# A change to a kernel

A Trainium2 kernel in raw Bass. Each change is traced through the code before it is run; then its result is given, and at the end why.

## The inputs

The reference program's inputs, by name, type and shape:

~~~text
x: float32 [4, 512, 512]
ctx_2048: float32 [4, 1601, 512]
L0_attn_Wi: float32 [512, 512]
L0_attn_Wf: float32 [512, 512]
L0_attn_Wg: float32 [512, 512]
L0_attn_Wo: float32 [512, 512]
L0_attn_gnorm_w: float32 [512]
L0_xattn_Wq: float32 [512, 512]
L0_xattn_Wk: float32 [512, 512]
L0_xattn_Wv: float32 [512, 512]
L0_ffn_w_ln1: float32 [512]
L0_ffn_wq: float32 [512, 512]
L0_ffn_bq: float32 [512]
L0_ffn_wk: float32 [512, 512]
L0_ffn_bk: float32 [512]
L0_ffn_wv: float32 [512, 512]
L0_ffn_bv: float32 [512]
L0_ffn_wo: float32 [512, 512]
L0_ffn_w_ln2: float32 [512]
L0_ffn_w_router: float32 [512, 8]
L0_ffn_w_gate_e: float32 [8, 512, 352]
L0_ffn_w_up_e: float32 [8, 512, 352]
L0_ffn_w_down_e: float32 [8, 352, 512]
L0_ffn_w_sh_gate: float32 [512, 1408]
L0_ffn_w_sh_up: float32 [512, 1408]
L0_ffn_w_sh_down: float32 [1408, 512]
L0_ffn_w_sh_eg: float32 [512, 1]
~~~

## The kernel

This version passes the check below. Parts that the changes do not touch are left out, as marked.

~~~python
import math
from contextlib import ExitStack
import numpy as np
import concourse.bass as bass
from concourse import mybir
F32 = mybir.dt.float32
F32R = mybir.dt.float32r
BF16 = mybir.dt.bfloat16
ALU = mybir.AluOpType
ACT = mybir.ActivationFunctionType
AX_X = mybir.AxisListType.X
P = 128
B, T, H = 4, 512, 512
KC = H // P
TT = T // P
N = 512
# ... lines 17 to 24 left out
SH, SD = 16, 32
# ... lines 26 to 32 left out
    def __init__(self, eng, sem, base=0):
        self.eng, self.sem, self.base, self.n = eng, sem, base, 0
# ... lines 35 to 49 left out
    def sb(self, name, shape, dt=F32):
        return self.stack.enter_context(self.nc.sbuf_tensor(self.tag + name, shape, dt))
    def banks(self):
        psum = self.stack.enter_context(self.nc.psum_tensor(self.tag + "psum", [P, 8, N], F32))
        return psum, [psum[:, i, :] for i in range(8)]
    def sem(self, *names):
        got = [self.nc.alloc_semaphore(self.tag + n) for n in names]
        self.sems += got
        return got if len(got) > 1 else got[0]
# ... lines 59 to 83 left out
def product3(pe, out, lhs_hi, lhs_lo, rhs_hi, rhs_lo, chunks, first=True, last=True):
    terms = [(a, b) for c in range(chunks) for a, b in ((lhs_hi, rhs_hi), (lhs_hi, rhs_lo), (lhs_lo, rhs_hi))]
    for i, (a, b) in enumerate(terms):
        c = i // 3
        mm = pe.matmul(out, a(c), b(c), start=first and i == 0, stop=last and i == len(terms) - 1)
    return mm
# ... lines 90 to 102 left out
        self.w_hi, self.w_lo = (E.tile(f"c_w{i}", (2 + 2 * i) * U, KC, 2 * H, dt=F32R) for i in range(2))
# ... lines 104 to 106 left out
        self.ms, self.rr = (E.tile(f"c_roots{i}", 16 * U + i * UNIT_BUFS * XH, UNIT_BUFS, XH) for i in range(2))
class LayerNorm:
    STEPS = 3 * TT
    def __init__(self, dve, X, row, tiles, own, s_ve, s_rstd, s_apart, b):
        self.dve, self.X, self.row, self.own, self.b = dve, X, row, own, b
        self.stats, self.mv, self.ve, self.rstd = tiles
        self.s_ve, self.s_rstd, self.s_apart = s_ve, s_rstd, s_apart
    def tile(self, t):
        return one(self.X[:, bass.ds(self.row(t), 1), :])
    def statistics(self, t):
        self.own.done(self.dve.bn_stats(self.stats[:, t, :], self.tile(t)))
# ... lines 118 to 123 left out
    def scale(self, s_each=None, ts=range(TT)):
        self.dve.wait_ge(self.s_rstd, self.b + 1)
        for t in ts:
            xt = self.tile(t)
            ins = self.dve.tensor_scalar(xt, xt, self.mv[:, t, 0:1], self.rstd[:, t:t + 1], ALU.subtract, ALU.mult)
            if s_each is None:
                self.own.done(ins)
            else:
                ins.then_inc(s_each, 1)
        if s_each is None:
            self.own.wait()
# ... lines 135 to 144 left out
        w_hi = [E.tile(f"w_hi{i}", at * U, KC, H, dt=F32R) for i, at in enumerate((0, 2, 4, 10))]
        w_lo = [E.tile(f"w_lo{i}", at * U, KC, H, dt=F32R) for i, at in enumerate((1, 3, 5, 11))]
# ... lines 147 to 150 left out
        ahead = CrossStart(E)
# ... lines 152 to 161 left out
        ones = m.sb("ones", [P, 1])
        half = m.sb("half", [P, XH])
        ms = m.sb("ms", [P, TT])
        rr = m.sb("rr", [P, TT])
        stats = m.sb("stats", [P, TT, 6])
        mv = m.sb("mv", [P, TT, 2])
        ve = m.sb("ve", [P, TT])
        rstd = m.sb("rstd", [P, TT])
# ... lines 170 to 174 left out
        s_const, s_gw, s_X = m.sem("const", "gw", "X")
# ... lines 176 to 178 left out
        s_whi, s_wlo, s_x, s_xhi, s_xlo = m.sem("whi", "wlo", "x", "xhi", "xlo")
        s_gate, s_sig, s_v, s_free, s_o = m.sem("gate", "sig", "v", "free", "o")
        s_og, s_ohi, s_olo, s_acc = m.sem("og", "ohi", "olo", "acc")
        s_y, s_ss, s_z, s_ms, s_r, s_ve, s_rstd = m.sem("y", "ss", "z", "ms", "r", "ve", "rstd")
# ... lines 183 to 233 left out
            def squares(n):
                b, t = divmod(n, KC)
                pool.wait_ge(s_o, n + 1)
                if n:
                    pool.wait_ge(s_acc, n)
                if t == 0:
                    pool.tensor_tensor(sumsq[:, 0, :], o[:, n % 2, :], o[:, n % 2, :], ALU.mult).then_inc(s_acc, 1)
                else:
                    own.done(pool.tensor_tensor(osq[:], o[:, n % 2, :], o[:, n % 2, :], ALU.mult))
                    own.wait()
                    if t == 1 and b:
                        pool.wait_ge(s_ss, b)
                    pool.tensor_tensor(sumsq[:, t % 2, :], sumsq[:, (t - 1) % 2, :], osq[:], ALU.add).then_inc(s_acc, 1)
# ... lines 247 to 425 left out
            def statistics(norm):
                dve.wait_ge(s_z, norm.b * TT + TT)
                for t in range(TT):
                    norm.statistics(t)
                norm.variances()
# ... lines 431 to 539 left out
        self.kind, self.i, self.index, self.nth = kind, i, index, nth
        self.normalise = []
class Timeline:
# ... lines 543 to 547 left out
    NQ = XH // HG
# ... lines 549 to 554 left out
        self.items, self.nths, self.of = [], {"X": TT}, {}
# ... lines 556 to 558 left out
        at = {p.index: p for p in self.items}
# ... lines 560 to 566 left out
        self.normalise = [[] for _ in self.fill]
# ... lines 568 to 570 left out
    def put(self, kind, i):
        nth = self.nths[kind] = self.nths.get(kind, 0) + 1
        self.items.append(Piece(kind, i, len(self.items), nth))
        self.of[kind, i] = self.items[-1]
        return self.items[-1]
# ... lines 576 to 676 left out
        self.ahead = put_at["T", B * self.UPB - 1] + 2
# ... lines 678 to 683 left out
def cross_attention(nc, X, regions, first, begun, ident, d):
    line = Timeline()
    NQ, KU, TILES, UNITS = line.NQ, line.KU, line.TILES, line.UNITS
# ... lines 687 to 690 left out
    kd = nc.dram_tensor("kd", (B * KC * 2 * P, CT * P), F32).ap().rearrange("(b c p r) n -> b c p r n", b=B, c=KC, r=2)
# ... lines 692 to 698 left out
    with ExitStack() as stack:
        m = Memory(nc, stack, "c_")
        R, S, A, Q = regions
        sw_hi, sw_lo, h_hi, h_lo, qk_hi, qk_lo = first
        N = Region(nc, m, "N", 2 * UNIT_BUFS * XH)
        assert (begun.offset, begun.offset + 64 * KC * H) == (R.offset, N.offset)
        w_hi, w_lo, wq_hi, wq_lo = begun.w_hi, begun.w_lo, begun.wq_hi, begun.wq_lo
# ... lines 706 to 714 left out
        at = PB * HG * T
# ... lines 716 to 724 left out
        ms, rr = begun.ms, begun.rr
        half = m.sb("half", [P, XH])
# ... lines 727 to 731 left out
        ss = m.sb("ss", [P, TT])
# ... lines 733 to 739 left out
        ve = m.sb("ve", [P, TT])
        rstd = m.sb("rstd", [P, TT])
        psum, bank = m.banks()
        score_banks = [psum[:, 2 * i:2 * i + 2, :] for i in range(3)]
        o_bank = bank[6]
        bank_of = lambda piece: bank[(piece.index - len(line.prologue)) % 8] if piece.index < len(line.prologue) else bank[7]
        s_apart = m.sem("apart")
        s_const, s_w, s_whi, s_wlo, s_warm = m.sem("const", "w", "whi", "wlo", "warm")
        s_c, s_chi, s_clo = m.sem(*[f"c{i}" for i in range(CB)]), m.sem("chi"), m.sem("clo")
        s_put, s_x, s_t, s_q, s_k, s_v = m.sem("put", "x", "t", "q", "k", "v")
        s_o, s_xo = m.sem("o", "xo")
        s_ms, s_r, s_kn, s_own = m.sem("ms", "r", "kn", "own")
# ... lines 752 to 754 left out
        s_sc, s_ex, s_pv, s_oc = m.sem("sc", "ex", "pv", "oc")
        s_ve, s_rstd, s_norm = m.sem("ve", "rstd", "norm")
        s_stage, s_shi, s_slo, s_small, s_angle = m.sem(*[f"stage{i}" for i in range(3)]), m.sem("shi"), m.sem("slo"), m.sem("small"), m.sem("angle")
        s_ss, s_sms, s_srr, s_xs, s_hhi, s_hlo = m.sem("ss", "sms", "srr", "xs", "hhi", "hlo")
# ... lines 759 to 830 left out
                    if (piece.kind, piece.i) == ("T", line.unit_of("KV", tile)):
# ... lines 832 to 964 left out
            def normalise(unit):
                w = width(unit)
                dve.wait_ge(s_r, unit + 1)
                src = heads(raw[:, unit % RB, 0:w])
                dve.tensor_tensor(src, src, rr[:, unit % RB, 0:w // XD].unsqueeze(2).to_broadcast([P, w // XD, XD]), ALU.mult).then_inc(s_kn, 1)
# ... lines 970 to 1124 left out
        def _(pe):
# ... lines 1126 to 1187 left out
            def scores(u):
                t = u // 2
                q, kt = divmod(t, CT)
                if u % 2 == 0:
                    if q == 0 and kt in line.FIRST:
                        pe.wait_ge(s_first[line.FIRST.index(kt)], 16 * (HG + 1 + (HG // 2 if kt == 0 else 0)))
                    if q == 1 and kt in line.SECOND:
                        pe.wait_ge(s_second[line.SECOND.index(kt)], 16 * (HG + 1 + (HG // 2 if kt == 0 else 0)))
                    if q > 1 and kt == 0:
                        pe.wait_ge(s_quad[q % 2], LOADS * (q // 2))
                if u >= 3:
                    pe.wait_ge(s_ex, u - 2)
                for s in range(2):
                    rows = slice(64 * s, 64 * s + 64)
                    mm = pe.matmul(score_banks[u % 3][:, s, :], kq[rows, q % 2, u % 2, kt * P:(kt + 1) * P], qq[rows, q % 2, u % 2, :], start=True, stop=True)
                mm.then_inc(s_sc, 1)
            def weighted(t):
                q, kt = divmod(t, CT)
                pe.wait_ge(s_ex, 2 * t + 2)
                if t == 0:
                    emptied(line.prologue[-2])
                if kt == 0 and q:
                    pe.wait_ge(s_oc, q)
                for j in range(HG):
                    mm = pe.matmul(o_bank[32 * j:32 * j + VW, :], vq[:, q % 2, kt, j, :], prob[:, t % PB, j, :], start=kt == 0, stop=kt == CT - 1)
                mm.then_inc(s_pv, 1)
# ... lines 1214 to 1230 left out
def first_step(regions):
    R, S, _, Q = regions
    w_hi = [R.tile(f"s_hi{i}", 2 * i * KC * H, KC, H, dt=F32R) for i in range(3)]
    w_lo = [R.tile(f"s_lo{i}", (2 * i + 1) * KC * H, KC, H, dt=F32R) for i in range(3)]
    h_hi, h_lo = (S.tile(f"s_h{i}", i * KC * T, KC, T, dt=F32R) for i in range(2))
    qk_hi, qk_lo = (Q.tile(f"s_qk{i}", i * 4 * T, 2, 2, T, dt=F32R) for i in range(2))
    return w_hi, w_lo, h_hi, h_lo, qk_hi, qk_lo
def experts_input(regions):
    R, _, A, _ = regions
# ... lines 1240 to 1242 left out
def experts_start(regions):
    S = regions[1]
    at = 2 * KC * MI
# ... lines 1246 to 1248 left out
    return S.tile("up_raw", 0, 2, KC, MI), wr, wr_hi, wr_lo, S.tile("logit", at, B * TT, NEXP + 1), S.tile("w2", at + B * TT * (NEXP + 1), KC)
class Item:
# ... lines 1251 to 1297 stand in the diff
    def root(self, kind, b):
        return self.roots.index((kind, b))
    def item(self, kind, n, i):
        nth = self.counts[kind] = self.counts.get(kind, 0) + 1
        if kind == "G" and n >= B - 2:
            bank = i
        elif kind == "R" and n == B - 1:
            bank = HEADS_AT_ONCE
        else:
            bank = 6 + self.spare % 2
            self.spare += 1
        self.items.append(Item(kind, n, i, len(self.items), nth, bank, self.user.get(bank)))
        self.user[bank] = self.items[-1]
        return self.items[-1]
    def find(self, kind, n, i):
        return next(x for x in self.items if (x.kind, x.n, x.i) == (kind, n, i))
def self_attention(nc, X, regions, first, ahead, hx, slots, ident, ident16, d):
    HPC = P // SD
    SCALE = SD ** -0.5
# ... lines 1317 to 1322 stand in the diff
        w_hi, w_lo, h_hi, h_lo, qk_hi, qk_lo = first
        U = Region(nc, m, "U", 8 * KC * MI)
        up_hi, up_lo = (U.tile(f"s_up{i}", i * 4 * KC * MI, 2, 2, KC, MI, dt=F32R) for i in range(2))
        AREA, FULL = 2 * KC * MI, KC * H
        areas = U.tile("s_areas", 0, 4, AREA)
        w_hi, w_lo = w_hi + [U.tile("s_w_hi3", AREA, KC, H, dt=F32R)], w_lo + [U.tile("s_w_lo3", 3 * AREA, KC, H, dt=F32R)]
# ... lines 1329 to 1337 left out
        sin, topx = (areas[:, 2 * i:2 * i + 2, AREA - T // 2:AREA] for i in range(2))
        topx = topx.rearrange("p a (t n) -> p a t n", n=P)
        pT = A.tile("s_pT", 0, 2, HPC, T)
        a_hi, a_lo = (A.tile(f"s_a{i}", (2 * HPC + i * RING) * T, RING, T, dt=F32R) for i in range(2))
        xs = A.tile("s_xs", (2 * HPC + 2 * RING) * T, TT, H)
        wo_raw = pT[:, 1]
# ... lines 1344 to 1356 stand in the diff
        psum, bank = m.banks()
# ... lines 1358 to 1364 stand in the diff
        s_xd, s_uphi, s_uplo = m.sem("xd", "uphi", "uplo")
        s_ss, s_ms, s_r, s_xs, s_put, s_hhi, s_hlo = m.sem("ss", "ms", "r", "xs", "put", "hhi", "hlo")
        s_vs, s_qb, s_tc, s_turned, s_sin, s_rot, s_hi, s_lo = m.sem("vs", "qb", "tc", "turned", "sin", "rot", "hi", "lo")
        s_max, s_top, s_ng, s_st, s_ex, s_pv = m.sem("max", "top", "ng", "st", "ex", "pv")
        s_rec, s_a, s_ahi, s_alo, s_x1, s_x = m.sem("rec", "a", "ahi", "alo", "x1", "x")
        s_in, s_ahead, s_wrhi, s_wr = m.sem("in0", "in1"), m.sem("ahead"), m.sem("wrhi"), m.sem("wr")
        s_ghi, s_glo, s_lt, s_lc = m.sem("ghi", "glo", "lt", "lc")
        s_ve, s_rstd, s_norm = m.sem("ve", "rstd", "norm")
# ... lines 1373 to 1376 left out
        def _(sp):
            sp.dma_start(wo_raw, d["wo"].rearrange("(k p) n -> p k n", p=P)).then_inc(s_w, 16)
            for dst, src in ((bqk[:], d["bqk"]), (sin, d["sin"].rearrange("p (a n) -> p a n", a=2)), (cos, d["cos"]), (w1[:], d["w1"]), (bv[:], d["bv"])):
                sp.dma_start(dst, src).then_inc(s_ld, 16)
            for at in range(0, SLOTS, B * T):
                rows = min(B * T, SLOTS - at)
# ... lines 1383 to 1389 stand in the diff
                        sp.dma_start(x_in[i], hx[i * T:(i + 1) * T].rearrange("(t p) n -> p t n", p=P)).then_inc(s_in[i], 16)
                    sp.wait_ge(s_put, line.find("A", STEPS - 1, 1).index + 1)
                    sp.dma_start(wr, d["wr"].rearrange("(k p) n -> p k n", p=P)).then_inc(s_ahead, 16)
                    sp.dma_start(w2, d["w2"]).then_inc(s_ahead, 16)
                    for j in range(2):
                        rows = d["sup"][j * P:(j + 1) * P].rearrange("p (k n) -> p k n", k=KC)
                        sp.dma_start(up_raw[:, j, :, 0:CHUNKS[0] * P], rows[:, :, 0:CHUNKS[0] * P]).then_inc(s_ahead, 16)
                for t in range(TT):
                    if b == B - 1 and t >= 2:
                        sp.wait_ge(s_xd, t - 1)
                    else:
                        sp.wait_ge(s_xs, line.root("O", b) * TT + t + 1)
# ... lines 1402 to 1404 left out
            sp.wait_ge(s_filled, 16 * -(-SLOTS // (B * T)))
# ... lines 1406 to 1422 stand in the diff
                if r >= 2:
                    pool.wait_ge(s_lo, r - 1)
                pool.tensor_tensor(rot[:, i], qk[:, i], cos, ALU.mult).then_inc(s_tc, 1)
                pool.wait_ge(s_tc, r + 1)
# ... lines 1427 to 1432 stand in the diff
                if n % KC == 2 and n // KC + 1 < B:
# ... lines 1434 to 1440 stand in the diff
                for i in range(2):
                    pool.wait_ge(s_hi, 2 * (n - 2) + i + 1)
# ... lines 1443 to 1449 stand in the diff
        def _(act):
            def squares(kind, b, ts):
                u = line.root(kind, b)
                for t in ts:
                    if u or t:
                        act.wait_ge(s_ss, u * TT + t)
                    if u and t == 0:
                        act.wait_ge(s_ms, u)
                    if (kind, b) == ("H", B - 1):
                        act.wait_ge(s_norm, LayerNorm.STEPS)
                    if kind == "O":
                        act.wait_ge(s_x1, b * TT + t + 1)
                    src = X[:, b * TT + t] if kind == "H" else xs[:, t]
                    act.activation(unused, src.rearrange("p (h n) -> p h n", h=HPC), ACT.Square, accum_out=ss[:, t:t + 1]).then_inc(s_ss, 1)
            def normalise(kind, b, ts):
                u = line.root(kind, b)
                act.wait_ge(s_ss, u * TT + TT)
                apart(act, s_r, u + 1, s_apart)
                for t in ts:
                    if kind == "H" and b > 2:
                        act.wait_ge(s_hx[t], 16 * (b - 2))
                    src = X[:, b * TT + t] if kind == "H" else xs[:, t]
                    act.activation(xs[:, t], src, ACT.Copy, scale=rr[:, t:t + 1]).then_inc(s_xs, 1)
            def take(item):
                src = bank_of(item)
                if item.kind in "HAVTG":
                    act.wait_ge(s_put, item.index + 1)
                if item.kind == "G":
                    if item.n == 0:
                        act.wait_ge(s_put, line.find("A", STEPS - 1, 1).index + 1)
# ... lines 1480 to 1486 stand in the diff
                if item.kind == "A":
                    r = 2 * (item.n - 2) + item.i
                    if r >= 2:
                        act.wait_ge(s_tc, r - 1)
                        act.wait_ge(s_turned, r - 1)
                    c = item.n % KC
                    act.activation(qk[:, item.i], src, ACT.Identity, bias=bqk[:, item.i, c:c + 1]).then_inc(s_qb, 1)
                if item.kind == "V":
# ... lines 1495 to 1501 stand in the diff
                if n >= RING:
                    act.wait_ge(s_put, line.find("O", (n - RING) // KC, TT - 1).index + 1)
                act.activation(a_hi[:, n % RING, :], a[:], ACT.Identity, bias=bv[:, n % KC:n % KC + 1]).then_inc(s_ahi, 1)
            for item in line.values[0:2]:
                take(item)
            act.wait_ge(s_w, 16)
            act.activation(w_hi[3], wo_raw, ACT.Copy).then_inc(s_whi, 1)
            take(line.values[2])
            take(line.turn[0])
            act.wait_ge(s_ld, 80)
            for n in range(STEPS):
                b, c = divmod(n, KC)
# ... lines 1514 to 1541 stand in the diff
                ts = slice(t * P, (t + 1) * P)
# ... lines 1543 to 1549 stand in the diff
                act.activation(up_hi[:, 0, j, :, 0:CHUNKS[0] * P], up_raw[:, j, :, 0:CHUNKS[0] * P], ACT.Copy).then_inc(s_uphi, 1)
            squares("O", B - 1, range(TT))
            normalise("O", B - 1, (0, 1))
            for item in line.behind:
                take(item)
        @block.vector
# ... lines 1556 to 1563 stand in the diff
                u = line.root(kind, b)
# ... lines 1565 to 1571 stand in the diff
                    dve.wait_ge(s_hhi, item.nth)
                    dve.scalar_tensor_tensor(h_lo[:, item.i, :], src, w1[:, item.i:item.i + 1], h_hi[:, item.i, :], ALU.mult, ALU.subtract).then_inc(s_hlo, 1)
                if item.kind == "A":
# ... lines 1575 to 1598 left out
                if item.kind == "R":
                    dve.wait_ge(s_put, item.index + 1)
                    dve.wait_ge(s_rot, 2 * (STEPS - 2))
                    if item.n >= 2:
                        dve.wait_ge(s_put, line.find("L", item.n - 2, 0).index + 1)
                    dve.tensor_copy(turned[item.n % 2][0:LG, :], src[0:LG, :]).then_inc(s_lt, 1)
# ... lines 1605 to 1665 stand in the diff
                out = a_lo[:, (STEPS - 1) % RING, ts]
                dve.scalar_tensor_tensor(out, a[:, ts], bv[:, KC - 1:KC], a_hi[:, (STEPS - 1) % RING, ts], ALU.add, ALU.subtract).then_inc(s_alo, 1)
            for t in range(TT):
                ts = slice(t * P, (t + 1) * P)
                dve.reciprocal(a[:, ts], sum_bank[:, ts]).then_inc(s_rec, 1)
# ... lines 1671 to 1677 left out
                dve.tensor_tensor(up_lo[:, 0, j, :, 0:CHUNKS[0] * P], up_raw[:, j, :, 0:CHUNKS[0] * P], up_hi[:, 0, j, :, 0:CHUNKS[0] * P], ALU.subtract).then_inc(s_uplo, 1)
# ... lines 1679 to 1685 stand in the diff
            mean("O", B - 1)
# ... lines 1687 to 1693 stand in the diff
                take(item)
        @block.tensor
        def _(pe):
            rows = [slice(SD * j, SD * j + SD) for j in range(HPC)]
            def put(item, part=None):
                dst = bank_of(item)
# ... lines 1700 to 1703 left out
                ts = slice(i * P, (i + 1) * P)
                k0, chunks = {None: (0, KC), 0: (0, KC - 1), 1: (KC - 1, 1)}[part]
                ends = {"first": part != 1, "last": part != 0}
# ... lines 1707 to 1716 left out
                if item.kind == "V":
                    if n:
                        pe.wait_ge(s_hlo, n * KC)
                    mm = product3(pe, dst, lambda k: h_hi[:, k0 + k, ts], lambda k: h_lo[:, k0 + k, ts],
                                  lambda k: w_hi[2][:, k0 + k, :], lambda k: w_lo[2][:, k0 + k, :], chunks, **ends)
# ... lines 1722 to 1729 stand in the diff
                    else:
                        pe.wait_ge(s_xs, line.root("O", n) * TT + TT)
                    src = x_in[n] if n < B - 2 else xs
                    for t in range(TT):
                        mm = pe.transpose(dst[:, t * P:(t + 1) * P], src[:, t, i * P:(i + 1) * P], ident[:])
# ... lines 1735 to 1740 left out
                if item.kind == "L":
                    pe.wait_ge(s_lt, n + 1)
                    for t in range(TT):
                        mm = pe.transpose(dst[:, t * LG:(t + 1) * LG], turned[n % 2][0:LG, t * P:(t + 1) * P], ident[0:LG, 0:LG])
                if item.kind == "T":
                    pe.wait_ge(s_top, (n + 1) * TT)
                    for t in range(TT):
# ... lines 1748 to 1825 stand in the diff
            for t in range(TT):
                if t < 2:
                    pe.wait_ge(s_xs, line.root("O", B - 1) * TT + t + 1)
# ... lines 1829 to 1841 left out
SLOTS = HALVES * P
# ... lines 1843 to 1863 left out
        self.chunks = [(0, P)] if self.turned else self.inner
# ... lines 1865 to 1875 left out
def moe(nc, X, regions, ahead, begun, hx, slots, ident, d, out):
    NR = NEXP + 1
    NI = len(IT)
# ... lines 1879 to 1883 left out
    first = [next(x.p for x in passes if x.stage == w) for w in range(stages)]
    R0, S2 = 2 * UNITS, 2 * UNITS + NTILES
    MIX = 2
# ... lines 1887 to 1896 left out
    with ExitStack() as stack:
        m = Memory(nc, stack, "m_")
        R, S, A, Q = regions
# ... lines 1900 to 1903 left out
        a_hi, a_lo = (A.tile(f"m_a{i}", at_a + i * 2 * NI * T, 2, NI, T, dt=F32R) for i in range(2))
# ... lines 1905 to 1909 left out
        U = Region(nc, m, "U", 8 * KC * MI)
# ... lines 1911 to 1913 left out
        half = m.sb("half", [P, TT])
        prob = m.sb("prob", [P, NTILE, NEXP])
        small = m.sb("small", [P, NTILE])
        before = m.sb("before", [P, NEXP, NEXP])
# ... lines 1918 to 1925 left out
        ones = m.sb("ones", [P, P], BF16)
# ... lines 1927 to 1935 left out
        mv, ve = S.tile("m_mv", at_s, TT, 2), S.tile("m_ve", at_s + 2 * TT, TT)
# ... lines 1937 to 1948 left out
        rstd = m.sb("rstd", [P, TT])
# ... lines 1950 to 1961 left out
        s_const, s_ex, s_mid, s_sg, s_placed = m.sem("const", "ex", "mid", "sg", "placed")
# ... lines 1963 to 1973 left out
        s_ve, s_rstd, s_fin, s_out, s_own2 = m.sem("ve", "rstd", "fin", "out", "own2")
# ... lines 1975 to 2544 left out
def program(nc, d, out, stop_after=9):
    with ExitStack() as stack:
# ... lines 2547 to 2549 left out
        X = m.sb("X", [P, B * TT, H])
        ident = m.sb("ident", [P, P])
        ident16 = m.sb("ident16", [P, P], BF16)
# ... lines 2553 to 2555 left out
        first = first_step(regions)
        ahead = experts_input(regions), experts_start(regions)
# ... lines 2558 to 2598 left out
        at, out = 0, []
# ... lines 2600 to 2629 left out
~~~

## The check

Each version is built for the chip and then run in the instruction-level simulator with its race detector on. The run must end, and the outputs must be finite and agree with the reference within bounds. A version can fail by a data race, a semaphore race, a deadlock, NaN or inf, wrong values, a read of memory that it has not written, or a refusal by the build. The simulator fills memory that was never written with NaN and refuses most reads of bytes that still belong to an earlier tile. The race detector takes semaphore waits and drains, with what follows from them, as order. Queue order serves between TensorE's matmuls and transposes, except in the row-tile case below; on another engine it does not order a compute instruction's write after an earlier compute instruction's read, whatever the distance. It also counts as data races, when nothing orders them, two engines on one PSUM bank and 32-partition quadrant, reads included; two matmuls from different row tiles of one tiling mode into one bank and quadrant; and two Pool instructions in which different Q7 cores both read or both write the same 16 partitions, the cores being counted from each operand's start partition. A wait on an engine's compute instruction covers its earlier compute instructions. Most reads of SBUF or PSUM bytes last written under another tensor's name are refused, padding included.

## Change 1, to the kernel above

~~~diff
--- before.py
+++ after.py
@@ -1251,47 +1251,62 @@
     def __init__(self, kind, n, i, index, nth, bank, old):
         self.kind, self.n, self.i, self.index, self.nth, self.bank, self.old = kind, n, i, index, nth, bank, old
 HEADS_AT_ONCE = P // SD
+ROUNDS = ((0,), (1, 3), (2,))
+MAXIMA = ((3,), (2, 0), (1,))
+NR = len(ROUNDS)
+TOPS = (1, 3, 4)
+BESIDE = T - P
+VALUES = (0, 1, 3, 2)
 class Steps:
     N = B * KC
     def __init__(self):
         self.items, self.counts, self.spare, self.user = [], {}, 0, {}
-        self.values = [self.item("V", 0, t) for t in range(3)]
+        self.values = [self.item("V", 0, t) for t in VALUES[0:3]]
         self.turn = [self.item("T", 0, 0)]
         self.early, self.late = [], []
         for n in range(self.N):
             b, c = divmod(n, KC)
             self.early.append([])
             self.late.append([])
-            for kt in range(TT):
+            for r in range(NR):
                 early, late = [], []
-                a = {0: (0, 2), 1: (0, 1), 2: (0, 1), 3: (0, 1)}[c]
-                if kt in a and n + 2 < self.N:
-                    early.append(self.item("A", n + 2, a.index(kt)))
-                if b and c == 0 and kt % 2:
-                    early.append(self.item("V", b, 2 + kt // 2))
-                if n == 0 and kt == 1:
-                    early.append(self.item("V", 0, TT - 1))
-                if c == 1 and kt == 3 and b:
-                    early += [self.item("O", b - 1, t) for t in range(2)]
-                if c == 2 and kt >= 2 and b:
-                    early.append(self.item("O", b - 1, kt))
-                if c == 3 and kt >= 2 and b + 1 < B:
-                    early.append(self.item("V", b + 1, kt - 2))
-                if c == 1 and kt in (1, 2) and b + 1 < B:
-                    late += [self.item("H", b + 1, 2 * (kt - 1) + k) for k in range(2)]
-                if n == self.N - 2 and kt < 2:
-                    early += [self.item("G", 0, 2 * kt + k) for k in range(2)]
-                if n == self.N - 2 and kt >= 2:
-                    late.append(self.item("RL"[kt - 2], 0, 0))
-                if n == self.N - 1 and kt < 2:
-                    early += [self.item("G", 1, 2 * kt + k) for k in range(2)]
+                product = lambda kind, at, i: early.append(self.item(kind, at, i))
+                if c == 0 and b and r == 1:
+                    product("V", b, VALUES[2])
+                if c == 3 and r == 1 and b + 1 < B:
+                    product("V", b + 1, VALUES[0])
+                if r < 2 and n + 2 < self.N:
+                    product("A", n + 2, r)
+                if c == 0 and r == 2:
+                    product("V", b, VALUES[3])
+                if c == 3 and r == 2 and b + 1 < B:
+                    product("V", b + 1, VALUES[1])
+                if n == self.N - 2 and r < 2:
+                    for k in range(2):
+                        product("G", 0, 2 * r + k)
+                if n == self.N - 1 and r == 0:
+                    product("R", 0, 0)
+                if n == self.N - 1 and r == 1:
+                    for k in range(KC):
+                        product("G", 1, k)
+                    product("L", 0, 0)
+                if n == self.N - 1 and r == 2:
+                    product("R", 1, 0)
+                if c == 1 and r == 2 and b + 1 < B:
+                    for k in range(2, KC):
+                        product("H", b + 1, k)
+                if c == 1 and r == 2 and b:
+                    product("O", b - 1, 0)
+                if c == 2 and b:
+                    product("O", b - 1, r + 1)
+                if c == 1 and r == 1 and b + 1 < B:
+                    late += [self.item("H", b + 1, k) for k in range(2)]
                 self.early[n].append(early)
                 self.late[n].append(late)
             if n + 1 < self.N:
                 self.turn.append(self.item("T", n + 1, 0))
         self.ahead = [self.item("G", B - 2, k) for k in range(KC)]
         self.last = [self.item("O", B - 1, t) for t in range(TT)]
-        self.between = [self.item("R", B - 3, 0)]
         self.behind = [self.item("G", B - 1, k) for k in range(KC)]
         self.end = [self.item(kind, n, 0) for kind, n in (("R", B - 2), ("L", B - 3), ("R", B - 1), ("L", B - 2), ("L", B - 1))]
         self.roots = [("H", 1), ("H", 2), ("O", 0), ("H", 3), ("O", 1), ("O", 2), ("O", 3)]
@@ -1317,6 +1332,7 @@
     RING = KC + 2
     line = Steps()
     STEPS = line.N
+    widths = (T, T, T - ROUNDS[2][0] * P)
     with ExitStack() as stack:
         m = Memory(nc, stack, "s_")
         R, S, A, Q = regions
@@ -1344,13 +1360,10 @@
         a = U.tile("s_a", AREA + FULL, T)
         negm = U.tile("s_negm", 2 * AREA + 4 * T, T, dt=F32R)
         sel = m.sb("sel", [P, P], F32R)
-        ones = m.sb("ones", [P, SD])
-        neg = m.sb("neg", [P, P], BF16)
-        half = m.sb("half", [P, TT])
-        ss = m.sb("ss", [P, TT])
-        ms = m.sb("ms", [P, TT])
-        rr = m.sb("rr", [P, TT])
+        neg = m.sb("neg", [P, 2, P], BF16)
         unused = pT[:, 1, :, T - P:T]
+        ones = pT[:, 1, 0, 0:SD]
+        half, ss, ms, rr = (pT[:, 1, 0, SD + i * TT:SD + (i + 1) * TT] for i in range(4))
         at = (2 * HPC + 2 * RING - 1) * T
         stats, mv = A.tile("s_stats", at, TT, 6), A.tile("s_mv", at + 32, TT, 2)
         ve, rstd = A.tile("s_ve", at + 48, TT), A.tile("s_rstd", at + 56, TT)
@@ -1358,7 +1371,7 @@
         s_apart = m.sem("apart")
         s_bank, o_bank, sum_bank = bank[0:HPC], bank[4], bank[5]
         bank_of = lambda item: bank[item.bank]
-        s_const, s_zero, s_ld, s_filled = m.sem("const", "zero", "ld", "filled")
+        s_const, s_zero, s_ones, s_ld, s_filled = m.sem("const", "zero", "ones", "ld", "filled")
         s_hx = m.sem(*[f"hx{t}" for t in range(TT)])
         s_w = m.sem("w")
         s_whi, s_wlo = m.sem("whi", "wlo")
@@ -1383,7 +1396,7 @@
                 sp.dma_start(slots[at:at + rows], d["x"][0:rows]).then_inc(s_filled, 16)
             for b in range(B):
                 if b == 2:
-                    sp.wait_ge(s_put, line.find("V", B - 1, TT - 1).index + 1)
+                    sp.wait_ge(s_put, line.find("V", B - 1, VALUES[3]).index + 1)
                     for i in range(2):
                         for t in range(TT):
                             sp.wait_ge(s_hx[t], 16 * (i + 1))
@@ -1406,17 +1419,16 @@
             sp.wait_ge(s_ahead, 64)
         @block.gpsimd
         def _(pool):
-            pool.memset(half[:], -0.5).then_inc(s_const, 1)
             pool.memset(neg[:], 0.0).then_inc(s_const, 1)
-            pool.wait_ge(s_const, 2)
+            pool.wait_ge(s_const, 1)
             pool.affine_select(out=neg[:], in_=neg[:], compare_op=ALU.is_ge, fill=-1e30, base=0,
-                               pattern=[[-1, P]], channel_multiplier=1).then_inc(s_const, 1)
+                               pattern=[[0, 2], [-1, P]], channel_multiplier=1).then_inc(s_const, 1)
             def inverse_root(kind, b):
                 u = line.root(kind, b)
                 pool.wait_ge(s_ms, u + 1)
                 if u:
                     pool.wait_ge(s_xs, u * TT)
-                pool.tensor_tensor(rr[:], ms[:], half[:], ALU.pow).then_inc(s_r, 1)
+                pool.tensor_tensor(rr, ms, half, ALU.pow).then_inc(s_r, 1)
             def rotate(n, i):
                 r = 2 * (n - 2) + i
                 pool.wait_ge(s_qb, r + 1)
@@ -1427,6 +1439,9 @@
                 pool.wait_ge(s_sin, r + 1)
                 pool.tensor_tensor(rot[:, i], rot[:, i], turned[i], ALU.add).then_inc(s_rot, 1)
             pool.wait_ge(s_ld, 80)
+            pool.wait_ge(s_ones, 1)
+            pool.memset(half, -0.5).then_inc(s_const, 1)
+            pool.wait_ge(s_const, 3)
             for n in range(2, STEPS):
                 for i in range(2):
                     rotate(n, i)
@@ -1434,7 +1449,7 @@
                     inverse_root("H", n // KC + 1)
                 if n % KC == 1 and n // KC >= 2:
                     inverse_root("O", n // KC - 2)
-                pool.wait_ge(s_st, KC * (n - 1))
+                pool.wait_ge(s_st, NR * (n - 1))
                 for i in range(2):
                     pool.wait_ge(s_rot, 2 * (n - 2) + i + 1)
                     pool.tensor_copy(qk_hi[:, n % 2, i], rot[:, i]).then_inc(s_hi, 1)
@@ -1443,7 +1458,7 @@
                     pool.tensor_tensor(qk_lo[:, n % 2, i], rot[:, i], qk_hi[:, n % 2, i], ALU.subtract).then_inc(s_lo, 1)
                 if n == 3:
                     pool.wait_ge(s_ve, 1)
-                    pool.tensor_tensor(rstd, ve, half[:], ALU.pow).then_inc(s_rstd, 1)
+                    pool.tensor_tensor(rstd, ve, half, ALU.pow).then_inc(s_rstd, 1)
             for b in (B - 2, B - 1):
                 inverse_root("O", b)
         @block.scalar
@@ -1480,7 +1495,7 @@
                     if item.n == B - 2:
                         act.wait_ge(s_put, line.find("G", 1, KC - 1).index + 1)
                     if item.n == B - 1:
-                        act.wait_ge(s_pv, STEPS * TT)
+                        act.wait_ge(s_pv, STEPS * NR)
                     act.activation(g_hi[item.n][:, item.i, :], src, ACT.Copy, scale=w2[:, item.i:item.i + 1]).then_inc(s_ghi, 1)
                 if item.kind == "H":
                     act.activation(h_hi[:, item.i, :], src, ACT.Copy, scale=w1[:, item.i:item.i + 1]).then_inc(s_hhi, 1)
@@ -1495,7 +1510,7 @@
                     act.activation(v[:, item.i, :], src, ACT.Copy).then_inc(s_vs, 1)
                 if item.kind == "T":
                     if item.n:
-                        act.wait_ge(s_st, KC * item.n)
+                        act.wait_ge(s_st, NR * item.n)
                     act.activation(negm[:], src, ACT.Copy, scale=-1.0).then_inc(s_ng, 1)
             def high_output(n):
                 act.wait_ge(s_a, n + 1)
@@ -1514,28 +1529,30 @@
                 if n == STEPS - 2:
                     act.wait_ge(s_ahead, 64)
                     act.activation(wr_hi, wr, ACT.Copy).then_inc(s_wrhi, 1)
-                for kt in range(TT):
-                    L = T - kt * P
-                    act.wait_ge(s_st, n * KC + kt + 1)
-                    if n * TT + kt >= 2:
-                        act.wait_ge(s_pv, n * TT + kt - 1)
-                    act.activation(pT[:, kt % 2, :, 0:L], psum[:, 0:HPC, 0:L], ACT.Exp, scale=SCALE).then_inc(s_ex, 1)
-                    if n == 0 and kt == 0:
+                for r in range(NR):
+                    act.wait_ge(s_st, n * NR + r + 1)
+                    act.wait_ge(s_pv, n * NR + r)
+                    act.activation(pT[:, 0, :, 0:widths[r]], psum[:, 0:HPC, 0:widths[r]], ACT.Exp, scale=SCALE).then_inc(s_ex, 1)
+                    if n == 0 and r == 0:
                         act.wait_ge(s_wlo, 1)
-                    if c == 1 and kt < 2 and b + 1 < B:
-                        normalise("H", b + 1, (2 * kt, 2 * kt + 1))
-                    if kt == 0 and n:
+                    if c == 1 and r < 2 and b + 1 < B:
+                        normalise("H", b + 1, (2 * r, 2 * r + 1))
+                    if r == 0 and n:
                         high_output(n - 1)
-                    if c == 0 and kt < 2 and b + 1 < B:
-                        squares("H", b + 1, (2 * kt, 2 * kt + 1))
-                    if c == 2 and kt == 0 and b:
+                    if c == 0 and r == 0 and b >= 2:
+                        normalise("O", b - 2, (2, 3))
+                    if c == 0 and r < 2 and b + 1 < B:
+                        squares("H", b + 1, (2 * r, 2 * r + 1))
+                    if c == 2 and r == 1 and b:
                         squares("O", b - 1, (0, 1))
-                    if c == 3 and kt == 0 and b:
+                    if c == 3 and r == 0 and b:
                         squares("O", b - 1, (2, 3))
-                    for item in line.early[n][kt] + line.late[n][kt]:
+                    for item in line.early[n][r] + line.late[n][r]:
                         take(item)
-                    if c == 3 and kt >= 2 and b:
-                        normalise("O", b - 1, (2 * kt - 4, 2 * kt - 3))
+                    if c == 3 and r == 2 and 0 < b < B - 1:
+                        normalise("O", b - 1, (0, 1))
+                    if n == STEPS - 1 and r:
+                        normalise("O", b - 1, (2 * r - 2, 2 * r - 1))
                 if n + 1 < STEPS:
                     take(line.turn[n + 1])
             for t in range(TT):
@@ -1543,7 +1560,7 @@
                 act.wait_ge(s_a, STEPS + t)
                 act.activation(a_hi[:, (STEPS - 1) % RING, ts], a[:, ts], ACT.Identity, bias=bv[:, KC - 1:KC]).then_inc(s_ahi, 1)
                 take(line.ahead[t])
-            act.wait_ge(s_pv, STEPS * TT)
+            act.wait_ge(s_pv, STEPS * NR)
             act.wait_ge(s_tc, 2 * (STEPS - 2))
             act.wait_ge(s_sin, 2 * (STEPS - 2))
             for j in range(2):
@@ -1556,8 +1573,7 @@
         def _(dve):
             def selectors():
                 dve.memset(sel[:].bitcast(F32), 0.0).then_inc(s_zero, 1)
-                dve.memset(ones[:], 1.0).then_inc(s_zero, 1)
-                dve.wait_ge(s_zero, 3)
+                dve.wait_ge(s_zero, 2)
                 for j in range(HPC):
                     dve.memset(sel[SD * j:SD * j + 1, :].bitcast(F32), 1.0).then_inc(s_zero, 1)
             def mean(kind, b):
@@ -1565,7 +1581,7 @@
                 dve.wait_ge(s_ss, u * TT + TT)
                 if u:
                     dve.wait_ge(s_r, u)
-                dve.tensor_scalar(ms[:], ss[:], 1.0 / H, 1e-6, ALU.mult, ALU.add).then_inc(s_ms, 1)
+                dve.tensor_scalar(ms, ss, 1.0 / H, 1e-6, ALU.mult, ALU.add).then_inc(s_ms, 1)
             def take(item):
                 src, r = bank_of(item), 2 * (item.n - 2) + item.i
                 if item.kind == "H":
@@ -1605,61 +1621,72 @@
                 if item.kind == "L":
                     dve.wait_ge(s_put, item.index + 1)
                     dve.tensor_copy(logit[:, item.n * TT:(item.n + 1) * TT, :], src[:, 0:TT * LG].rearrange("p (t n) -> p t n", t=TT)[:, :, 0:NEXP + 1]).then_inc(s_lc, 1)
-            def maximum(n, t):
-                dve.wait_ge(s_max, n * TT + TT - t)
+            def maximum(n, r):
+                dve.wait_ge(s_max, n * NR + r + 1)
                 if n:
                     dve.wait_ge(s_put, line.turn[n - 1].index + 1)
                 else:
                     dve.wait_ge(s_zero, 1)
-                dve.reduce_max(topx[:, t // 2, t % 2, ::SD], psum[:, 0:HPC, 0:(t + 1) * P], AX_X).then_inc(s_top, 1)
+                for at, t in zip((0, BESIDE), MAXIMA[r]):
+                    dve.reduce_max(topx[:, t // 2, t % 2, ::SD], psum[:, 0:HPC, at:at + (t + 1) * P], AX_X).then_inc(s_top, 1)
             def low_output(n):
                 dve.wait_ge(s_ahi, n + 1)
                 dve.scalar_tensor_tensor(a_lo[:, n % RING, :], a[:], bv[:, n % KC:n % KC + 1], a_hi[:, n % RING, :], ALU.add, ALU.subtract).then_inc(s_alo, 1)
             norm = LayerNorm(dve, X, lambda t: (B - 1) * TT + t, (stats, mv, ve, rstd), Count(dve, s_norm), s_ve, s_rstd, s_apart, 0)
             dve.memset(topx, 0.0).then_inc(s_zero, 1)
-            for t in reversed(range(TT)):
-                maximum(0, t)
-                if t == TT - 1:
+            for r in range(NR):
+                maximum(0, r)
+                if r == 0:
                     selectors()
             dve.wait_ge(s_ld, 80)
             dve.wait_ge(s_whi, 1)
             dve.tensor_tensor(w_lo[3], wo_raw, w_hi[3], ALU.subtract).then_inc(s_wlo, 1)
+            dve.wait_ge(s_wlo, 1)
+            dve.memset(ones, 1.0).then_inc(s_ones, 1)
             for n in range(STEPS):
                 b, c = divmod(n, KC)
                 if n == STEPS - 2:
                     dve.wait_ge(s_wrhi, 1)
                     dve.tensor_tensor(wr_lo, wr, wr_hi, ALU.subtract).then_inc(s_wr, 1)
-                for kt in range(TT):
-                    outputs = c == 1 and kt == TT - 1
-                    if outputs:
-                        for item in line.early[n][kt]:
+                behind = []
+                for r in range(NR):
+                    items = line.early[n][r] + line.late[n][r]
+                    if n == STEPS - 1 and r == 1:
+                        mean("O", b - 1)
+                    if r == NR - 1 and n + 1 < STEPS:
+                        behind = [x for x in items if x.kind == "O"]
+                        for item in items:
+                            if item.kind == "H":
+                                take(item)
+                        maximum(n + 1, r)
+                    else:
+                        if n + 1 < STEPS:
+                            maximum(n + 1, r)
+                        if r == 0 and n:
+                            low_output(n - 1)
+                        for item in items:
                             take(item)
-                    if n + 1 < STEPS:
-                        maximum(n + 1, TT - 1 - kt)
-                    if kt == 0 and n:
-                        low_output(n - 1)
-                    if not outputs:
-                        for item in line.early[n][kt]:
-                            take(item)
-                    for item in line.late[n][kt]:
-                        take(item)
+                    ts = ((0, 1), (2,), (3,))[r]
                     if n == 1:
-                        norm.statistics(kt)
-                        if kt == TT - 1:
+                        for t in ts:
+                            norm.statistics(t)
+                        if r == NR - 1:
                             norm.variances()
                     if n == 3:
-                        norm.scale(ts=(kt,))
-                    if c == 0 and kt == 2 and b + 1 < B:
+                        norm.scale(ts=ts)
+                    if c == 0 and r == 2 and b + 1 < B:
                         mean("H", b + 1)
-                    if c == 3 and kt == 0 and b:
+                    if c == 3 and r == 1 and 0 < b < B - 1:
                         mean("O", b - 1)
-                dve.wait_ge(s_pv, n * TT + TT)
+                dve.wait_ge(s_pv, NR * (n + 1))
                 if n:
                     dve.wait_ge(s_alo, n)
                 if n < STEPS - 1:
                     dve.reciprocal(a[:], sum_bank).then_inc(s_rec, 1)
                     dve.wait_ge(s_rec, n + 1)
                     dve.tensor_tensor(a[:], o_bank, a[:], ALU.mult).then_inc(s_a, 1)
+                for item in behind:
+                    take(item)
             def last_low(t):
                 ts = slice(t * P, (t + 1) * P)
                 dve.wait_ge(s_ahi, STEPS + t)
@@ -1679,7 +1706,7 @@
             for item in line.last[0:1] + line.ahead[0:2] + line.last[1:2] + line.ahead[2:4] + line.last[2:3]:
                 take(item)
             dve.wait_ge(s_lo, 2 * (STEPS - 2))
-            dve.wait_ge(s_st, STEPS * TT)
+            dve.wait_ge(s_st, STEPS * NR)
             dve.wait_ge(s_put, line.turn[-1].index + 1)
             low_weights(0)
             take(line.last[3])
@@ -1687,7 +1714,6 @@
             apart(dve, s_r, line.root("O", B - 1) + 1, s_apart)
             for t in (2, 3):
                 dve.tensor_scalar(xs[:, t], xs[:, t], rr[:, t:t + 1], None, ALU.mult).then_inc(s_xd, 1)
-            take(line.between[0])
             low_weights(1)
             r2, l1, r3, l2, l3 = line.end
             for item in line.behind + [l1, r2, l2, r3, l3]:
@@ -1722,8 +1748,9 @@
                 if item.kind == "O":
                     pe.wait_ge(s_wlo, 1)
                     pe.wait_ge(s_alo, (n + 1) * KC + (i if n == B - 1 else 0))
-                    at = lambda k: (n * KC + k) % RING
-                    mm = product3(pe, dst, lambda k: a_hi[:, at(k), ts], lambda k: a_lo[:, at(k), ts], lambda k: w_hi[3][:, k, :], lambda k: w_lo[3][:, k, :], KC)
+                    at = lambda k: (n * KC + k0 + k) % RING
+                    mm = product3(pe, dst, lambda k: a_hi[:, at(k), ts], lambda k: a_lo[:, at(k), ts],
+                                  lambda k: w_hi[3][:, k0 + k, :], lambda k: w_lo[3][:, k0 + k, :], chunks, **ends)
                 if item.kind == "G":
                     if n < B - 2:
                         pe.wait_ge(s_in[n], 16)
@@ -1748,78 +1775,86 @@
                         mm = pe.transpose(dst[:, t * P:(t + 1) * P], topx[:, t // 2, t % 2, :], ident[:])
                 if part != 0:
                     mm.then_inc(s_put, 1)
-            def maxima(n, t):
-                p, L, ts = n % 2, (t + 1) * P, slice(t * P, (t + 1) * P)
+            def maxima(n, r):
+                p, ts = n % 2, MAXIMA[r]
+                first, wide = ts[0] * P, len(ts)
                 for j in range(HPC):
-                    pe.matmul(s_bank[j][:, ts], ident16[:], neg[:], start=True, stop=False, skip_group_check=True)
-                for j in range(HPC):
-                    mm = pe.matmul(s_bank[j][:, 0:L], qk_hi[rows[j], p, 0, ts], qk_hi[rows[j], p, 1, 0:L], start=False, stop=True, skip_group_check=True)
+                    pe.matmul(s_bank[j][:, first:first + wide * P], ident16[:], neg[:, 0:wide, :].rearrange("p a n -> p (a n)"), start=True, stop=False, skip_group_check=True)
+                for at, t in zip((0, BESIDE), ts):
+                    L = (t + 1) * P
+                    for j in range(HPC):
+                        mm = pe.matmul(s_bank[j][:, at:at + L], qk_hi[rows[j], p, 0, t * P:L], qk_hi[rows[j], p, 1, 0:L], start=False, stop=True, skip_group_check=True)
                 mm.then_inc(s_max, 1)
-            def scores(n, kt):
-                p, L = n % 2, T - kt * P
-                ks, qs = slice(kt * P, (kt + 1) * P), slice(kt * P, T)
+            def scores(n, r):
+                p = n % 2
                 for i, (k_part, q_part) in enumerate(((qk_hi, qk_hi), (qk_lo, qk_hi), (qk_hi, qk_lo))):
+                    for at, kt in zip((0, BESIDE), ROUNDS[r]):
+                        for j in range(HPC):
+                            pe.matmul(s_bank[j][:, at:at + T - kt * P], k_part[rows[j], p, 1, kt * P:(kt + 1) * P], q_part[rows[j], p, 0, kt * P:T],
+                                      start=i == 0 and at == 0, stop=False, skip_group_check=True)
+                if r == 0:
+                    pe.wait_ge(s_ng, n + 1)
+                for at, kt in zip((0, BESIDE), ROUNDS[r]):
                     for j in range(HPC):
-                        pe.matmul(s_bank[j][:, 0:L], k_part[rows[j], p, 1, ks], q_part[rows[j], p, 0, qs], start=i == 0, stop=False)
-                if kt == 0:
-                    pe.wait_ge(s_ng, n + 1)
-                for j in range(HPC):
-                    pe.matmul(s_bank[j][:, 0:L], sel[rows[j], :], negm[rows[j], qs], start=False, stop=True)
-                for j in range(HPC):
-                    mm = pe.matmul(s_bank[j][:, 0:P], neg[:], ident16[:], start=False, stop=True, skip_group_check=True)
+                        mm = pe.matmul(s_bank[j][:, at:at + T - kt * P], sel[rows[j], :], negm[rows[j], kt * P:T], start=False, stop=True, skip_group_check=True)
+                for at, kt in zip((0, BESIDE), ROUNDS[r]):
+                    for j in range(HPC):
+                        mm = pe.matmul(s_bank[j][:, at:at + P], neg[:, 0, :], ident16[:], start=False, stop=True, skip_group_check=True)
                 mm.then_inc(s_st, 1)
-            def weighted(n, kt):
-                c, L, qs = n % KC, T - kt * P, slice(kt * P, T)
-                pe.wait_ge(s_ex, n * TT + kt + 1)
-                if kt == 0 and n:
+            def weighted(n, r):
+                c, b = n % KC, n // KC
+                pe.wait_ge(s_ex, n * NR + r + 1)
+                if r == 0 and n:
                     pe.wait_ge(s_a, n)
-                if n % KC == 0:
-                    pe.wait_ge(s_vs, n // KC * TT + kt + 1)
-                for j in range(HPC):
-                    hd = c * HPC + j
-                    pe.matmul(o_bank[rows[j], qs], v[:, kt, hd * SD:(hd + 1) * SD], pT[:, kt % 2, j, 0:L], start=kt == 0, stop=True, skip_group_check=True)
-                for j in range(HPC):
-                    mm = pe.matmul(sum_bank[rows[j], qs], ones[:], pT[:, kt % 2, j, 0:L], start=kt == 0, stop=True, skip_group_check=True)
+                if n == 0 and r == 0:
+                    pe.wait_ge(s_ones, 1)
+                if c == 0:
+                    pe.wait_ge(s_vs, b * TT + TOPS[r])
+                for at, kt in zip((0, BESIDE), ROUNDS[r]):
+                    for j in range(HPC):
+                        hd = c * HPC + j
+                        pe.matmul(o_bank[rows[j], kt * P:T], v[:, kt, hd * SD:(hd + 1) * SD], pT[:, 0, j, at:at + T - kt * P], start=kt == 0, stop=True, skip_group_check=True)
+                for at, kt in zip((0, BESIDE), ROUNDS[r]):
+                    for j in range(HPC):
+                        mm = pe.matmul(sum_bank[rows[j], kt * P:T], ones, pT[:, 0, j, at:at + T - kt * P], start=kt == 0, stop=True, skip_group_check=True)
                 mm.then_inc(s_pv, 1)
             put(line.values[0])
-            pe.wait_ge(s_const, 3)
-            maxima(0, TT - 1)
-            put(line.values[1])
-            for t in reversed(range(TT - 1)):
-                pe.wait_ge(s_top, TT - 1 - t)
-                maxima(0, t)
-                if t == TT - 2:
-                    put(line.values[2])
+            pe.wait_ge(s_const, 2)
+            for r in range(NR):
+                if r:
+                    put(line.values[r])
+                    pe.wait_ge(s_top, TOPS[r - 1])
+                maxima(0, r)
             put(line.turn[0])
-            pe.wait_ge(s_zero, 3 + HPC)
+            pe.wait_ge(s_zero, 2 + HPC)
             for n in range(STEPS):
                 more = n + 1 < STEPS
-                for kt in range(TT):
-                    if kt == 0:
+                for r in range(NR):
+                    if r == 0:
                         if n >= 2:
                             pe.wait_ge(s_lo, 2 * (n - 1))
                     elif more:
-                        pe.wait_ge(s_top, (n + 1) * TT + kt)
+                        pe.wait_ge(s_top, (n + 1) * TT + TOPS[r - 1])
                     else:
-                        pe.wait_ge(s_ex, n * TT + kt)
-                    scores(n, kt)
-                    early, late = line.early[n][kt], line.late[n][kt]
-                    parted = early[-1] if more and kt < 2 and early and not late and early[-1].kind in "AV" else None
+                        pe.wait_ge(s_ex, n * NR + r)
+                    scores(n, r)
+                    early, late = line.early[n][r], line.late[n][r]
+                    parted = early[-1] if more and r < 2 and early and not late and early[-1].kind in "AVO" else None
                     for item in early:
                         put(item, 0 if item is parted else None)
                     if more:
-                        if kt == 0 and n:
+                        if r == 0 and n:
                             pe.wait_ge(s_hi, 2 * n)
-                        pe.wait_ge(s_ex, n * TT + kt + 1)
-                        maxima(n + 1, TT - 1 - kt)
-                    weighted(n, kt)
+                        pe.wait_ge(s_ex, n * NR + r + 1)
+                        maxima(n + 1, r)
+                    weighted(n, r)
                     if parted:
                         put(parted, 1)
                     for item in late:
                         put(item)
                 if more:
                     put(line.turn[n + 1])
-            for item in line.ahead + line.last + line.between:
+            for item in line.ahead + line.last:
                 put(item)
             for item in line.behind:
                 pe.wait_ge(emptied[item.old.kind], item.old.nth)
~~~

### Trace

1. The hunks in order.
 - `Steps`: three rounds per step, `ROUNDS=((0,),(1,3),(2,))`, `MAXIMA=((3,),(2,0),(1,))`, `TOPS=(1,3,4)`. V tiles go in order 0,1,3,2, the O/H/G/R/L items move, and `between` disappears.
 - `self_attention` setup: `widths=(512,512,256)`. `ones`, `half`, `ss`, `ms`, `rr` become slices of `pT[:,1]`, `neg` is doubled, and `s_ones` is new.
 - SP: waits for `V(B-1, VALUES[3])`.
 - Pool: `half` is set later, and `s_st` counts by NR.
 - ACT: `exp` uses only `pT[:,0]`, and the normalise/squares slots move.
 - DVE: `maximum` by rounds, `behind` list, moved means.
 - PE: `maxima`, `scores`, `weighted` pack two blocks per bank; O may be split.

2. Columns of a score bank. Round 1 of `scores` puts kt=1 at 0..384 and kt=3 at 384..512; round 2 puts kt=2 at 0..256. `exp` reads `widths` 512, 512, 256, which matches. Round 1 of `maxima` masks from `first=256` for 256 columns: the diagonal of t=2 (256..384) and t=0 placed at 384..512. Round 0 masks 384..512; round 2 masks 128..256. All correct.

3. Does kt=3 in `scores` accumulate on stale data, having `start` false? `start=i == 0 and at == 0` clears the bits of the whole 2 KiB bank. The Trainium skill's PSUM page says a matmul without the first flag overwrites where the bit is clear, so the first kt=3 write overwrites and later ones add. In `maxima` the mask clears the bank, the masked columns add and the others overwrite. Bank j always receives row tile j in the 32-row mode, so no two row tiles meet in one bank.

4. `weighted` order is kt 0, 1, 3, 2 with `start=kt == 0`. kt=0 covers all 512 columns of each head's quadrant, and the rest add. `s_vs` waits: round 1 reads v[1] and v[3]; V order 0,1,3 gives count 3 = `TOPS[1]`. Round 2 needs 4. These fit.

5. Overwriting v. V(1,0) is taken by ACT at n=3, r=1 after `act.wait_ge(s_pv, n * NR + r)` = 10, so weighted(3,0), the last reader of v[0], is complete. V(1,1) at r=2 has s_pv 11, after kt=1. V(1,3) and V(1,2) come at n=4, when s_pv is at least 13. Each overwrite has its wait.

6. Could a split V deadlock, `weighted` waiting for it while part 1 comes afterwards? At c=0, r=1 the list is V then A, and A exists for n=4, 8, 12 since n+2<16. Thus `early[-1]` is A. At r=2 `r < 2` forbids splitting. No cycle; O and A are not read by that `weighted`.

7. Banks 0..3 across the loop: scores(n,r), `s_ex`, maxima(n+1,r), one or two reduces, then `pe.wait_ge(s_top, (n + 1) * TT + TOPS[r - 1])`. `s_top` rises 1, 3, 4 as reduces finish. For r=0, `put(turn[n])` has waited for all four. The last step waits `s_ex` n*3+r instead.

8. `pT[:,0]` is single buffered: exp(n,r) waits s_pv 3n+r, covering weighted(n,r-1), or the preceding step's last round. First trip 0, n=1 r=0 needs 3, n=15 r=2 needs 47; weighted(15,1) supplies it.

9. New tenants of `pT[:,1]`. `wo_raw` fills it by DMA. ACT reads it (s_w 16, then s_whi), DVE reads it (s_whi, then s_wlo). DVE waits `s_wlo` 1 before `memset(ones)`. Pool waits `s_ones` before `half`. ACT waits `s_wlo` at n=0, r=0 before `squares`. So every writer follows both readers. `ones` is head 0 columns 0..32, the four small arrays 32..48, `unused` 384..512: disjoint. All carry the name s_pT. PE waits `s_ones` at n=0, r=0.

10. `s_const`: mask 1 and 2, `half` 3. Could `half` satisfy PE's wait for 2? `half` follows s_ones, s_wlo, s_whi, and ACT's take of values[1], which PE puts only after that wait. So no mixed increment.

11. Late life of `rr`. G(3) waits for s_pv 48, which suggests g lies over pT; its address is left out. ACT takes G(3) only after `s_put`, and PE's last transposes follow `s_xs` and the left-out wait for t>=2, presumably `s_xd`. ACT's read of `rr` precedes its s_xs increments; DVE's precede s_xd.

12. Roots in order H1,H2,O0,H3,O1,O2,O3. O0: squares at n=6 and 7 (r=0), mean at n=7 r=1, Pool's O0 root after rotate(9), normalise (0,1) at n=7 r=2 and (2,3) at n=8 r=0. Pool's H3 root at its n=10 waits s_xs 12, reached there. Does ACT at n=7 r=2 wait on itself? The root needs A(9,1), taken by ACT and DVE in r=1, and the mean, which follows on DVE. Not circular. O2: DVE's mean is first at n=15 r=1; s_ss 24 comes from r=0; Pool then needs s_xs 20, which O1 gives at n=12.

13. `behind`: at r=2 only O is delayed; H is taken before `maximum`. At n=5 PE puts H2, H3, O0; O0 shares H2's bank, so it needs H2 emptied, and DVE does that first. O0 is then emptied after the step's division, which needs only `s_pv` and `s_alo`. At n=7 r=0 squares(2,3) need O(0,3), taken at the end of step 6. Clear.

14. h buffers: H(b+1) chunks 0,1 are late in c=1 r=1, after A(4b+3,1); ACT takes that A on its `s_put` before H. The ring: high_output(4b+2) runs at step 4b+3, and O(b-1,3) was put at step 4b+2. Fine.

15. R/L: R(0) at n=15 r=0, L(0) in r=1 waits `s_lt` 1, which DVE gives in r=0. R(1) in r=2 uses the other `turned`. The `end` list finds L(0) and R(1) already done. `s_zero` totals 1+1+4 = 6 = `2 + HPC`. `VALUES[3]`=2 is truly the last V put.

16. Stores of xs: O2's writes into xs at n=14 for tiles 2,3 need O1 tiles 2,3, normalised at n=12, to be stored; the wait in DVE's O branch is left out. The change leaves that branch alone.

17. No fault was found. The riskiest new access is the small arrays inside `pT[:,1]`, closed by `dve.wait_ge(s_wlo, 1)` ahead of `s_ones` and ACT's wait for `s_wlo`. The remaining risk lies in the left-out waits around xs and the g tiles. The forecast is that the version passes.

Verdict before the run: it passes the check (chance of passing: 77 in 100).

### Result

The version deadlocked.

~~~text
DeadlockException: Deadlock detected!
simulate(): machine quiescent with 5 timeline(s) still parked — deadlock:
  Core 0: PE waits for DVE, DVE waits for PE.
  Core 0: PE is stuck at I-20377 (EventSemaphore, just before kernel.py:88): s_glo (Sem150) is 0 and must be >= 1. DVE I-17092 (TensorScalarPtr, kernel.py:1614) would add 1, but comes 3 instructions after I-17087, where DVE is stuck; 15 more instructions would add to it.
  Core 0: DVE is stuck at I-17087 (EventSemaphore, just before kernel.py:1631): s_max (Sem132) is 45 and must be >= 46. PE I-20396 (Matmult, kernel.py:1786) would add 1, but comes 18 instructions after I-20377, where PE is stuck; 2 more instructions would add to it.
  Core 0: SP is stuck at I-15595 (DMACopy, kernel.py:1415): s_xs (Sem120) is 20 and must be >= 21. ACT I-16485 (Activation, kernel.py:1487) would add 1, but comes 29 instructions after I-16438, where ACT is stuck; 5 more instructions would add to it.
  Core 0: ACT is stuck at I-16438 (EventSemaphore, just before kernel.py:1535): s_st (Sem135) is 43 and must be >= 44. PE I-20452 (Matmult, kernel.py:1802) would add 1, but comes 71 instructions after I-20377, where PE is stuck; 4 more instructions would add to it.
  Core 0: PL is stuck at I-15936 (EventSemaphore, just before kernel.py:1431): s_ms (Sem118) is 5 and must be >= 6. DVE I-17133 (TensorScalarPtr, kernel.py:1584) would add 1, but comes 28 instructions after I-17087, where DVE is stuck; 1 more instruction would add to it.
~~~

## Trying a fix

PE stands at `s_glo` >= 1, DVE at `s_max` >= 46. As 46 = 15 * 3 + 0 + 1, DVE is in `maximum(15, 0)`, in step 14, round 0. There `Steps` lists G(0,0), G(0,1), O(2,1) as early, on the two spare banks. O(2,1) reuses G(0,0)'s bank, so its first part needs that tile's `s_glo`. DVE takes G only after `maximum`, while PE issues `maxima(15, 0)` only after every early item. The change set this off by adding `product("O", b - 1, r + 1)` beside two early G items; round 1 repeats it with O(2,2) behind G(0,2). Step 13 of the trace cleared only H, H, O. A repair must leave at most two puts before `maxima`. Listing G as late, created after O, keeps put order and bank order equal and leaves DVE's maximum first.

~~~diff
--- before.py
+++ after.py
@@ -1282,7 +1282,4 @@
                 if c == 3 and r == 2 and b + 1 < B:
                     product("V", b + 1, VALUES[1])
-                if n == self.N - 2 and r < 2:
-                    for k in range(2):
-                        product("G", 0, 2 * r + k)
                 if n == self.N - 1 and r == 0:
                     product("R", 0, 0)
@@ -1302,4 +1299,6 @@
                 if c == 1 and r == 1 and b + 1 < B:
                     late += [self.item("H", b + 1, k) for k in range(2)]
+                if n == self.N - 2 and r < 2:
+                    late += [self.item("G", 0, 2 * r + k) for k in range(2)]
                 self.early[n].append(early)
                 self.late[n].append(late)
~~~

O(2,1) now follows O(2,0), emptied at the end of step 13, and O(2,2) follows G(0,0), emptied in round 0. G(0,1) and G(0,3) wait for an O that DVE takes once `maxima` is out. Both O items become unsplit, as `late` is not empty; item indices still match put order. From step 15 on, the bank chain has no cycle in the printed code. The risk is a race in the tail over `xs`, the g tiles or `rr`, which the deadlock hid. Chance of passing: 77 in 100.

The patched version passed the check.

The run confirms that the cycle is gone and no race lay behind it; the patched version was not run on a chip. The patch cures the fault. It gives up the split of O(2,1) and O(2,2), and puts all four G(0,k) behind `weighted`. "A repair must leave at most two puts before `maxima`" is false: by the printed code, DVE could also take G before `maximum`, as it takes H at r = 2 (not run). The wait inside `put` for a bank's earlier tile is in left-out lines; that O(2,1) waits for G(0,0) there is read from PE's stop at `s_glo` >= 1 and from the order in which `Steps` hands out banks.

## Why change 1 failed

With two spare banks, a third early item waits for the first to be drained. Where DVE drains the first, as with G and H here, that works before `maxima` only if DVE does so ahead of `maximum`. Before the change, G stood at `kt < 2` and O at `kt >= 2`, so no round of that step had more than two early items.

These are ordinary semaphore waits in a cycle, so a chip would hang too (not run); the Trainium skill's page on debugging hangs names unsatisfiable semaphore waits as a cause.

The trace in hindsight. The forecast before the first run was wrong. No step visited the early lists of n = 14. Step 13 saw the right pattern, "O0 shares H2's bank, so it needs H2 emptied", but tested it only for H, H, O at r = 2, where DVE takes H before `maximum`. At r = 0 and 1 the order is the reverse.

Step 6 asked only whether a split item starves `weighted`. It did not ask whether part 0 can get its bank ahead of `maxima`.

The two conditions `n == self.N - 2 and r < 2` and `c == 2 and b` both hold at n = 14, and counting gives three items on two banks. Folding four rounds into three made G and O overlap. Step 17 put the remaining risk around xs and the g tiles; the fault lay in the item lists and the order of DVE's calls, which the diff shows, and the patched version passed with those waits as they were.

To carry over. When a schedule is folded into fewer rounds, list the items of every round, the last steps included, and compare the count issued before a cross-engine handshake with the banks available, given where the draining engine sits relative to that handshake.
